# A change to a kernel

A Trainium2 kernel in Tile. Each change is traced through the code before it is run; then its result is given, and at the end why.

## The inputs

From the reference program:

~~~python
kernel_name = 'mk_gnn_resnorm_d1_gnn_r8_36cd62'
_drawn_inputs = setup_inputs
def setup_inputs(seed: int=0):
    np.random.seed(seed)
    _w = jnp.asarray
    def _rec_inputs():
        import jax
        import jax.numpy as jnp
        _gk = jax.random.key(seed)
        x = -0.000202 + 1 * jax.random.normal(jax.random.fold_in(_gk, 1), (12500, 128), jnp.float32)
        _s = jax.random.randint(jax.random.fold_in(_gk, 2), (100000,), 0, 12500, jnp.int32)
        _d = jax.random.randint(jax.random.fold_in(_gk, 3), (100000,), 0, 12500, jnp.int32)
        _loop = jnp.arange(12500, dtype=jnp.int32)
        src = jnp.concatenate([_s, _d, _loop])
        dst = jnp.concatenate([_d, _s, _loop])
        _o = jnp.argsort(dst, stable=True)
        src = src[_o]
        dst = dst[_o]
        edge_attr_128 = -4.21973e-05 + 0.999841 * jax.random.normal(jax.random.fold_in(_gk, 11), (212500, 128), jnp.float32)
        return (x, src, dst, edge_attr_128)
    x, src, dst, edge_attr_128 = _rec_inputs()
    def _L0_gnn_setup():
        import jax, jax.numpy as jnp
        import numpy as np
        NUM_HEADS = 8
        BN_EPS = 1e-05
        ATTN_EPS = 1e-06
        key = jax.random.key(seed)
        N, E, D = (6250, 75000, 128)
        ks = jax.random.split(key, 7)
        s = 1.0 / np.sqrt(D).astype(np.float32)
        return {'x': jax.random.normal(ks[0], (N, D), jnp.float32), 'edge_attr': jax.random.normal(ks[1], (E, D), jnp.float32), 'WQ': jax.random.normal(ks[2], (D, D), jnp.float32) * s, 'WK': jax.random.normal(ks[3], (D, D), jnp.float32) * s, 'WV': jax.random.normal(ks[4], (D, D), jnp.float32) * s, 'WE': jax.random.normal(ks[5], (D, D), jnp.float32) * s, 'bn_gamma': jnp.ones((D,), jnp.float32), 'bn_beta': jnp.zeros((D,), jnp.float32), 'edge_index': jax.random.randint(ks[6], (2, E), 0, N, dtype=jnp.int32)}
    _L0_gnn_all = _L0_gnn_setup()
    _L0_gnn_in = {k: v for k, v in _L0_gnn_all.items() if k in ('WQ', 'WK', 'WV', 'WE', 'bn_gamma', 'bn_beta')}
    del _L0_gnn_all
    return {'x': x, 'src': src, 'dst': dst, 'edge_attr_128': edge_attr_128, 'L0_gnn_WQ': _L0_gnn_in['WQ'], 'L0_gnn_WK': _L0_gnn_in['WK'], 'L0_gnn_WV': _L0_gnn_in['WV'], 'L0_gnn_WE': _L0_gnn_in['WE'], 'L0_gnn_bn_gamma': _L0_gnn_in['bn_gamma'], 'L0_gnn_bn_beta': _L0_gnn_in['bn_beta']}
def setup_inputs(seed=0):
    import zlib
    import numpy as np
    out = dict(_drawn_inputs(seed))
    spreads = {'L0_gnn_bn_gamma': (1.0, 0.2), 'L0_gnn_bn_beta': (0.0, 0.1)}
    factors = {}
    for name, (base, spread) in spreads.items():
        noise = np.random.default_rng([zlib.crc32(name.encode()), seed]).standard_normal(out[name].shape)
        drawn = base * np.exp(spread * noise) if base else spread * noise
        out[name] = jnp.asarray(drawn.astype(out[name].dtype))
    for name, factor in factors.items():
        out[name] = (out[name] * factor).astype(out[name].dtype)
    return out
~~~

## The kernel

This version passes the check below. Parts that the changes do not touch are left out, as marked.

~~~python
from contextlib import ExitStack
import concourse.bass as bass
import concourse.tile as tile
from concourse import mybir
from concourse.bass import ds
from concourse._compat import with_exitstack
F32 = mybir.dt.float32
BF16 = mybir.dt.bfloat16
U8 = mybir.dt.uint8
I32 = mybir.dt.int32
AF = mybir.ActivationFunctionType
OP = mybir.AluOpType
AX = mybir.AxisListType
ET = mybir.EngineType
P = 128
# ... lines 16 to 52 stand in the diff
    n, r = divmod(T - sum(LAST), U)
    sizes = [U] * n + [r] * (r > 0) + list(LAST)
    assert n > 1 and len(sizes) % 2 == 0
    starts = [sum(sizes[:g]) for g in range(len(sizes))]
    cuts = list(range(0, N - 64, CH)) + [N - 64, N]
    due = {}
    at = [t * N // T for t in starts]
    low = [max(0, a - MARGIN) for a in at]
    high = [min(N, a + MARGIN) for a in at]
    for j, c in enumerate(cuts[1:]):
        need = (c + (64 if c < N - CH else 24)) * T
        g = next((g for g, t in enumerate(starts) if t * N >= need), None)
        if g is not None:
            due.setdefault(g, []).append(j)
            low[g] = max(low[g], c)
    shift = [a // RING * RING - PAD + RING * wraps(a, b) for a, b in zip(low, high)]
    return sizes, starts, cuts, due, [float(a) for a in low + high + shift]
def wraps(low, high):
    return high + WN > (low // RING + 1) * RING
def col_plan(sizes):
    full = sizes.count(U) // 2
    groups, end = [], P
    while FIRST_COL + -(-end // COLS) - 1 + COL_LAG < full:
        groups.append(max(NX, FIRST_COL + -(-end // COLS) - 1 + COL_LAG))
        end += P
# ... lines 78 to 84 stand in the diff
        while g in used:
            g += 1
        if g >= full:
            return groups
        used.add(g)
# ... lines 90 to 101 stand in the diff
        if g >= full:
            return tiles, at
        used.add(g)
        tiles.append(g)
# ... lines 106 to 112 stand in the diff
    tc: tile.TileContext,
    x: bass.AP,
    xT: bass.AP,
    src: bass.AP,
    rsrc: bass.AP,
    dst: bass.AP,
    dstb: bass.AP,
    eaT: bass.AP,
# ... lines 121 to 129 left out
):
    nc = tc.nc
    N, D = out.shape
    T = src.shape[1]
    NW = dstb.shape[1]
    usizes, ustarts, cuts, due, bounds = plan(N, T)
    NG = NW // 2
    sizes = [usizes[2 * g] + usizes[2 * g + 1] for g in range(NG)]
# ... lines 138 to 143 stand in the diff
    rows = ctx.enter_context(tc.tile_pool(name="rows", bufs=1))
    lps = ExitStack()
    pps = ExitStack()
    psp = pps.enter_context(tc.tile_pool(name="psum", bufs=1, space=bass.MemoryType.PSUM))
    wp = lps.enter_context(tc.tile_pool(name="work", bufs=2))
    tps = ExitStack()
    tab = tps.enter_context(tc.tile_pool(name="table", bufs=1))
    late = []
    kvd = dram.tile([N, 2 * P], F32, name="kvd")
    full = usizes.count(U) // 2
    hT = dram.tile([P, N], F32, name="hT")
# ... lines 155 to 166 stand in the diff
        n = min(SEC, T - s * SEC)
        t = wp.tile([P, SEC], I32, name=names, bufs=2)
        if s:
            nc.sync.dma_start(t[:, :n], of[:, s * SEC:s * SEC + n])
        return t
# ... lines 172 to 174 left out
    def part(secs, e, n):
        a = e % SEC
        assert a + n <= SEC
        return secs[e // SEC][:, a:a + n]
    load_section(0)
    nc.scalar.dma_start(SRC[0][:, :nxg * G], src[:, :nxg * G])
    w_kv = consts.tile([P, 2 * P], F32, name="w_kv")
    nc.sync.dma_start(w_kv[:, :P], wk)
# ... lines 183 to 189 stand in the diff
    def load_xT(upto):
        while loaded[0] < min(upto, N):
            c = loaded[0]
            n = min(512 if c < 1024 else 1024, N - c)
# ... lines 194 to 196 left out
    base_i = consts.tile([P, NW], I32, name="base_i")
    base_at = consts.tile([1, NW], I32, name="base_at")
    w_q = consts.tile([P, P], F32, name="w_q")
    w_e = consts.tile([P, P], F32, name="w_e")
    gb = consts.tile([P, 2], F32, name="gb")
    def load_rest():
# ... lines 203 to 205 left out
        nc.scalar.dma_start(w_e, we)
        nc.scalar.dma_start(SRC[0][:, nxg * G:], src[:, nxg * G:SEC])
# ... lines 208 to 214 left out
    def xt_tile():
        if late:
            return late[0].tile([P, 4, P], F32, name="xtl", bufs=1)
        return tab.tile([P, 4, P], F32, name="xt", bufs=2)
# ... lines 219 to 225 left out
    ident = consts.tile([P, P], F32, name="ident")
    nc.vector.tensor_scalar(ident, iota_ps, piota, None, op0=OP.is_equal)
    wiota = consts.tile([P, 1], F32, name="wiota")
    nc.vector.tensor_copy(wiota[:WN], piota[:WN])
    nc.vector.tensor_scalar(wiota[WN:], piota[WN:], float(-WN), None, op0=OP.add)
    cent = consts.tile([P, P], F32, name="cent")
    nc.vector.tensor_scalar(cent, ident, -1.0 / P, None, op0=OP.add)
    ones = consts.tile([P, 1], F32, name="ones")
    nc.vector.memset(ones, 1.0)
    eps = consts.tile([P, 1], F32, name="eps")
    nc.vector.memset(eps, 1e-5)
    nc.vector.memset(hx[:, N:], 0.0)
    stats = consts.tile([P, NCH, 6], F32, name="stats")
    KV, XG, SLOT, PAIR = {}, {}, {}, {}
    free = list(range(NSLOT))
    pending = list(range(nxg, NG))
    table = [False]
# ... lines 243 to 251 stand in the diff
        KV[g] = lambda a, b, c, n=P: v[:, a:b, c:c + n]
    def gather(out, table, e):
        return nc.gpsimd.indirect_dma_start(out=out, out_offset=None, in_=table,
                                            in_offset=bass.IndirectOffsetOnAxis(ap=part(SRC, e, 1), axis=0))
    queued = []
    BY = {}
    def by(key, step):
        BY[key] = step
        return step
    def issue(n=0):
        while len(queued) > n:
            f, *a = queued.pop(0)
            f(*a)
    def pace(step):
        if queued:
            f, *a = queued.pop(0)
            tc.add_manual_dep(f(*a).ins, step.ins.name,
                              mybir.DependencyInfo(mybir.DependencyClass.Sync, mybir.DependencyReason.DATA),
                              reason="pace")
    col_tiles = col_plan(usizes)
    tot = len(col_tiles) * P
# ... lines 273 to 282 stand in the diff
    rows_in = [tc.alloc_semaphore(f"rows_in{i}") for i in range(NSEM)]
    kvb = kvd.bitcast(U8).rearrange("n d -> (n d)")
    BY_ROW = {}
    XC = {}
    nc.vector.memset(col_ids, 0)
    def load_ids(to, n, first, total, batch=ROOM):
        two = to.rearrange("p (k n) -> p k n", k=2)
        m, rest = divmod(total, 2 * n)
        for p, j, k, c, w in ((0, 0, m, 2, n), (m, 0, 1, 1, min(rest, n)), (m, 1, 1, 1, rest - n)):
            for b, a in enumerate(range(0, w, batch)):
                u = min(batch, w - a)
                if k:
                    nc.sync.dma_start(two[p:p + k, j:j + c, b * ROOM:b * ROOM + u], bass.AP(
                        tensor=rsrc.tensor, offset=rsrc.offset + first + n * (2 * p + j) + a,
# ... lines 297 to 303 stand in the diff
        for ids in (col_ids, v_ids):
            nc.vector.tensor_scalar(ids, ids, 4, HX, op0=OP.mult, op1=OP.add)
    def whole_words(at, start, last):
        return at.with_bounds(min_val=start, max_val=start + 4 * last, guaranteed_mod_val=0, out_of_modulus=4)
    def load_at(engine, ids, q, pitch, k, n, of):
        at, n = q % 2 * pitch + k * ROOM, min(of, n - k * of)
        _, offs = nc.values_load_multi_w_load_instructions(
            ids[q // 2:q // 2 + 1, at:at + n], engines=(engine,), min_val=HX,
            max_val=HX + 4 * (N - 1), skip_runtime_bounds_check_because="node ids")
        return [o.with_bounds(min_val=HX, max_val=HX + 4 * (N - 1), guaranteed_mod_val=0, out_of_modulus=4)
                for o in offs]
    def column(at):
        return hx8[:, ds(at - HX, 4)].bitcast(F32)
    OFFV = {}
    def load_v(g, k):
        q = g - FIRST_COL
        if 0 <= q < -(-tot_v // V_COLS):
            OFFV[g, k] = load_at(ET.DVE, v_ids, q, V_PITCH, k, V_COLS, V_LOAD)
    def fetch_v(g, k, a=0, n=V_LOAD):
        offs = OFFV.get((g, k), ())[a:a + n]
# ... lines 324 to 330 stand in the diff
        q = g - FIRST_COL
        if 0 <= q < -(-tot // COLS):
            OFFS[g, k] = load_at(ET.Activation, col_ids, q, PITCH, k, COLS, LOAD)
    def fetch_cols(g, k):
        for r, off in zip(range((g - FIRST_COL) * COLS + k * LOAD, tot), OFFS.get((g, k), ())):
            t = col_tiles[r // P]
            if t not in XC:
                XC[t] = late[0].tile([P, P], F32, name="xc", bufs=2)
            nc.scalar.activation(XC[t][:, r % P:r % P + 1], column(off), AF.Copy)
    def col_tile(g):
        q = (g - FIRST_COL) * COLS
# ... lines 342 to 354 stand in the diff
            d = nc.sync.dma_start(BY_ROW[k][r % P:r % P + 1, :].bitcast(U8), kvb[ds(off, 8 * P)].unsqueeze(0))
            d.then_inc(rows_in[k % NSEM], 16)
            tc.no_tile_sem_insts.add(d.ins.name)
            tc.add_to_no_dep_group(f"rows{k}", d.ins)
    def rows_out(g):
        k = (g - FIRST_ROW - ROW_LAG + 1) * SP_ROWS // P - 1
# ... lines 361 to 386 stand in the diff
        if g % 2 == 0:
            PAIR[g // 2] = free.pop(0)
            t = slot(PAIR[g // 2])
        XG[g] = t[:, (g % 2) * G * P:(g % 2 + 1) * G * P].rearrange("p (g d) -> p g d", d=P)
        for j in range(G):
            queued.append((gather, XG[g][:, j, :], x, g * G + j))
    for _ in range(11):
        f, *a = queued.pop(0)
        f(*a)
    turn = [0]
    def evac(o, i, act=None):
        turn[0] += 1
        if act or (act is None and turn[0] % 2):
            return nc.scalar.activation(o, i, AF.Copy)
        return nc.vector.tensor_copy(o, i)
    def wide():
# ... lines 403 to 409 stand in the diff
        ps = turned()
        for j in range(4):
            nc.tensor.transpose(ps[:, j, :], XG[g][:, a + j, :], ident)
        evac(XT[g, a], ps, act)
    def project(g, a, ps_kv, act=None):
        for c in (0, 2):
            ps = ps_kv()
# ... lines 417 to 423 stand in the diff
        return f(g) if 0 <= g < NG else None
    runs = []
    for w, k in enumerate(usizes):
        if runs and runs[-1][2] == k and runs[-1][1] - runs[-1][0] < RUN:
            runs[-1][1] = w + 1
        else:
            runs.append([w, w + 1, k])
    def rel(e, n):
        return part(REL, e, n).bitcast(F32)
    def vw(r, as_int=False):
        a = part(REL, ustarts[r[0]], (r[1] - r[0]) * r[2])
# ... lines 435 to 437 left out
    base_f = consts.tile([P, NW], F32, name="base_f")
    lim = consts.tile([P, NW], F32, name="lim")
    keep = consts.tile([P, NG], F32, name="keep")
    carry = consts.tile([P, NG], F32, name="carry")
# ... lines 442 to 455 left out
    def locate_ring():
# ... lines 457 to 462 left out
        at, by = line(0), line(1)
        nc.vector.tensor_tensor(at, at, base_f[0:1, :], op=OP.max)
        nc.vector.tensor_tensor(at, at, by, op=OP.min)
        by = line(2)
        nc.vector.tensor_tensor(ring_i, at, by, op=OP.subtract)
        nc.vector.tensor_scalar(ring_i, ring_i, 4, RX, op0=OP.mult, op1=OP.add)
        nc.vector.tensor_tensor(at, at, base_f[0:1, :], op=OP.not_equal)
        nc.vector.memset(bad[:, len(runs):], 0.0)
        nc.vector.tensor_reduce(bad[0:1, len(runs):], at, axis=AX.X, op=OP.add)
    def locate():
        nc.vector.tensor_copy(base_f, base_i)
        nc.vector.tensor_scalar(base_at, base_i[0:1, :], 4, HX, op0=OP.mult, op1=OP.add)
        nc.vector.tensor_sub(lim[:, :NW - 1], base_f[:, 1:], base_f[:, :NW - 1])
        nc.vector.memset(lim[:, NW - 1:], float(P))
        of = lim.rearrange("p (g h) -> p g h", h=2)
        for h in (0, 1):
            r = slice(h * WN, (h + 1) * WN)
            nc.vector.tensor_scalar(keep[r], of[r, :, h], wiota[r], None, op0=OP.is_gt)
        nc.vector.memset(carry[:WN], 0.0)
        nc.vector.tensor_scalar(carry[WN:], of[WN:, :, 1], wiota[WN:], None, op0=OP.is_equal)
        nc.vector.tensor_scalar(lim, lim, WN - 0.5, None, op0=OP.min)
    def place(r, later=None):
# ... lines 485 to 492 stand in the diff
                    f(*a)
            else:
                later.extend(steps)
    def turn_places(t, n):
# ... lines 497 to 503 stand in the diff
        nc.tensor.transpose(spare_ps[:n], of, ident)
    def store_places(t, n):
        row = wp.tile([P, P], U8, name="relrow", bufs=2)
        nc.vector.tensor_copy(row[:n], spare_ps[:n])
        if t + n <= full * G:
            for h in (0, 1):
                nc.scalar.dma_start(relT[h, t // 2:(t + n) // 2, :], row[h * n // 2:(h + 1) * n // 2])
        else:
            assert t >= full * G
            nc.scalar.dma_start(rel_end[t - full * G:t - full * G + n, :], row[:n])
    placing = []
    def place_step(of):
        if placing and placing[0][0] == of:
# ... lines 517 to 519 left out
    def places(h, g, n):
        return bass.AP(tensor=relT.tensor, offset=relT.offset + (h * full + g) * U * P, ap=[[0, WN], [1, n * U * P]])
# ... lines 522 to 548 left out
    def norm_scale(at=0):
# ... lines 550 to 558 left out
    def check(i):
        if i < len(runs):
# ... lines 561 to 566 left out
            if r[0] % 2 == 0 and r[2] > 1:
                first = [a[:, :n].rearrange("p (a b) k -> p a b k", b=min(n, 2))[:, :, 0, :k]
# ... lines 569 to 574 left out
        elif i == len(runs):
            t = wp.tile([P, 1], F32, name="bad1", bufs=1)
# ... lines 577 to 579 left out
            ps = spare_ps
            nc.tensor.matmul(ps[0:1, 0:1], t, ones, start=True, stop=True)
            nc.vector.tensor_copy(bad_i, ps[0:1, 0:1])
    B4 = 4 * P
    NY = -(-N // B4)
    assert B4 == CH
    XR = {}
    todo = list(range(NY - 2))
    done = set()
    def width(i):
        return min(B4, N - i * B4)
# ... lines 591 to 597 stand in the diff
    def old(i):
# ... lines 599 to 623 stand in the diff
            n = 2 if g % 2 == 0 and g + 1 < NG else 1
            _, at = nc.values_load_multi_w_load_instructions(
                base_at[0:1, 2 * g:2 * (g + n)], engines=(ET.Activation,), min_val=HX, max_val=HX + 4 * N,
                skip_runtime_bounds_check_because="node ids")
            at = [whole_words(a, HX, N) for a in at]
            for k in range(n):
                BASE[g + k] = at[2 * k:2 * k + 2]
        XW[g] = wp.tile([P, P], F32, name="xw", bufs=8)
        for h in (0, 1):
            nc.scalar.activation(XW[g][:, h * WN:(h + 1) * WN], hx8[:, ds(BASE[g][h] - HX, 4 * WN)].bitcast(F32), AF.Copy)
    def onehot(g):
        n, m = usizes[2 * g], usizes[2 * g + 1]
        k = n + m
        t = wp.tile([P, G * WN + 1], F32, name="oh", bufs=3)
        one = t[:, :k * WN].rearrange("p (a b) -> p a b", b=WN)
        OH[g] = [one[:, j, :] for j in range(k)] + [t[:, G * WN:]]
        r = rel(starts[g], k)
        nc.vector.tensor_tensor(OH[g][k], r[:, n - 1:n], lim[:, 2 * g:2 * g + 1], op=OP.is_equal)
        by(("one", g), nc.vector.tensor_tensor(one, iota_ps[:, None, :WN].to_broadcast([P, k, WN]),
                                               r[:, :, None].to_broadcast([P, k, WN]), op=OP.is_equal))
    def turned_onehot(g):
        OT[g] = wp.tile([P, U * P], F32, name="ot", bufs=2)
        if usizes[2 * g] == usizes[2 * g + 1] == U:
            by(("ot", g), nc.vector.tensor_scalar(OT[g], RB[g], wiota, None, op0=OP.is_equal))
        else:
            for h in (0, 1):
                r, m = slice(h * WN, (h + 1) * WN), usizes[2 * g + h] * P
                nc.vector.tensor_scalar(OT[g][r, :m], RB[g][r, :m], wiota[r], None, op0=OP.is_equal)
    PQ, QS = {}, {}
    def q_mm(g):
        PQ[g] = sum_ps[:, W:W + P]
        return nc.tensor.matmul(PQ[g], XW[g], w_q, start=True, stop=True)
# ... lines 656 to 692 stand in the diff
        for a, b in ranges(g, h):
            step = nc.vector.tensor_reduce(SS[g][:, a:b, :], KV[g](a, b, 0).rearrange("p t (h d) -> p t h d", d=DH),
                                           axis=AX.X, op=OP.add)
        PARTS.setdefault(g, []).append(step)
    def clip_exp(g, h=None):
        a, b = (0, nt(g)) if h is None else halves(g)[h]
        if not h:
            MSG[g] = wp.tile([P, G, W], F32, name="msg", bufs=2)
        s = SS[g][:, a:b, :]
        nc.vector.tensor_scalar(s, s, 5.0, -5.0, op0=OP.min, op1=OP.max)
        by(("exp", g), nc.scalar.activation(exp_ps(g)[:, a:b, :], s, AF.Exp))
        nc.scalar.activation(MSG[g][:, a:b, P:], s, AF.Exp)
    def message(g, h=None):
        for a, b in ranges(g, h):
            step = nc.vector.tensor_tensor(
                MSG[g][:, a:b, :P].rearrange("p t (h d) -> p t h d", d=DH),
                KV[g](a, b, P).rearrange("p t (h d) -> p t h d", d=DH),
                exp_ps(g)[:, a:b, :, None].to_broadcast([P, b - a, H, DH]), op=OP.mult)
        SENT[g] = step
# ... lines 712 to 714 left out
    def gather_sum(g):
        AGG[g] = sum_ps[:, :W]
        n, m = usizes[2 * g:2 * g + 2]
        assert min(n, m) > 1
        for j in range(max(n, m)):
# ... lines 720 to 723 left out
            for h, k in ((0, n), (1, m)):
                if j < k:
                    by(("sum", g), nc.tensor.matmul(AGG[g][h * WN:(h + 1) * WN], OH[g][h * n + j],
                                                    MSG[g][:, h * n + j, :], start=(j == 0), stop=(j == k - 1)))
    def sums_out(g):
        OS[g] = wp.tile([P, W], F32, name="os", bufs=2)
        nc.scalar.activation(OS[g], AGG[g], AF.Copy)
    def denom(g):
        RZ[g] = wp.tile([P, H], F32, name="rz", bufs=2)
        nc.vector.tensor_scalar(RZ[g], OS[g][:, P:], 1e-6, None, op0=OP.add)
    def recip(g):
        nc.vector.reciprocal(RZ[g], RZ[g])
    def attn(g):
        AT[g] = wp.tile([P, P], F32, name="at", bufs=2)
        by(("at", g), nc.vector.scalar_tensor_tensor(
            AT[g].rearrange("p (h d) -> p h d", d=DH), OS[g][:, :P].rearrange("p (h d) -> p h d", d=DH),
            keep[:, g:g + 1], RZ[g][:, :, None].to_broadcast([P, H, DH]), op0=OP.mult, op1=OP.mult))
# ... lines 741 to 747 stand in the diff
    def x_out(g):
        if g not in AT_RING:
            n = 2 if g % 2 == 0 and g + 1 < NG else 1
            _, at = nc.values_load_multi_w_load_instructions(
                ring_i[0:1, 2 * g:2 * (g + n)], engines=(ET.Activation,), min_val=RX,
                max_val=RX + 4 * (2 * PAD + RING - WN), skip_runtime_bounds_check_because="clipped")
# ... lines 754 to 756 left out
        for h in (0, 1):
            w, at, new = 2 * g + h, AT_RING[g][h], NEW[g][:, h * WN:(h + 1) * WN]
            if wraps(low[w], high[w]):
                at = whole_words(nc.s_assert_within(at, RX, RX + 4 * (2 * PAD - WN),
                                                    skip_runtime_bounds_check_because="clipped"),
                                 RX, 2 * PAD - WN)
                nc.scalar.activation(ring8[:, 4 * RING:][:, ds(at - RX, 4 * WN)].bitcast(F32), new, AF.Copy)
            nc.scalar.activation(ring8[:, ds(at - RX, 4 * WN)].bitcast(F32), new, AF.Copy)
# ... lines 765 to 772 left out
    def table_rows(b):
        t = table_tile(b // 4)
        for q in range(b, min(b + 4, NB), 2):
            ps = wide()
            m = min(2, NB - q)
            for i in range(m):
# ... lines 779 to 781 left out
                nc.tensor.matmul(ps[:n, i, :], at, w_kv, start=True, stop=True)
            fl = min(m, N // P - q)
            if fl:
                step = evac(t[:, q - b:q - b + fl, :], ps[:, :fl, :])
            if fl < m:
                nc.vector.tensor_copy(t[:n, q - b + fl, :], ps[:n, fl, :])
        full = min(4, N // P - b)
        if full == 4:
            nc.sync.dma_start(kvd[b * P:(b + 4) * P, :].rearrange("(p c) d -> p c d", c=4), t)
        elif full > 0:
            nc.sync.dma_start(kvd[b * P:(b + full) * P, :].rearrange("(c p) d -> p c d", p=P), t[:, :full, :])
        if b + 4 > N // P and N % P:
            r0 = N // P * P
            nc.sync.dma_start(kvd[r0:N, :], t[:N - r0, N // P - b, :])
        while len(queued) > max(0, nxg * G - 11 - 12 * (b // 4 + 1) // 5):
            pace(step)
# ... lines 798 to 805 stand in the diff
    first_step = NQ - len(steps) - 5
    assert first_step > 3 and max(piece) < first_step + 14
    windows = {first_step + 2: (0, 1), first_step + 8: (2, 3)}
    for q in range(NQ):
# ... lines 810 to 814 left out
        for g, a in piece.get(q, []):
            if a == 0:
                i = free.pop(0)
                kv_view(g, (i, slot(i)))
            turn_x(g, a)
        table_rows(4 * q)
        for g, a in piece.get(q, []):
# ... lines 822 to 831 left out
    load(1)
# ... lines 833 to 839 left out
    placed = {i: max(4, r[0] // 2 - 12) for i, r in enumerate(runs)}
    checks = {NG // 8: [0], NG - 6: [len(runs)]}
    for i in range(1, len(runs)):
        checks.setdefault(placed[i] + 2, []).append(i)
    assert max(placed.values()) + 2 < NG - 6
    steady[0] = True
    def bn_parts(a, b):
        for w in range(a, b):
            for j in due.get(w, []):
# ... lines 849 to 855 stand in the diff
    def part_of_x(i, ps):
        for k, m in blocks(i):
            nc.tensor.matmul(ps[:m, k, :], old(i)[:, k * P:k * P + m], cent, start=(k == 0), stop=False)
    PX = {}
    def ahead(i):
        if i in AHEAD:
            r = BANKS[i % len(BANKS)]
            PX[i] = psp.tile([P, 4, P], F32, name=r, bufs=BANKS.count(r))
# ... lines 864 to 869 left out
        recip(g)
        attn(g)
    for g in range(NG - 2):
        within(load_rel, g + 3)
# ... lines 874 to 888 stand in the diff
        within(clip_exp, g)
        within(turned_onehot, g + 2)
        if g >= 2:
            denom(g - 2)
            fetch_v(g, 0, 4, 4)
            recip(g - 2)
            fetch_v(g, 0, 8, 4)
            attn(g - 2)
        fetch_v(g, 1)
# ... lines 898 to 905 stand in the diff
        cols_mm(g)
        paced = g >= LATE + 4
        if not paced:
            issue()
        else:
# ... lines 911 to 920 stand in the diff
            if (k + 1) * LOAD < COLS:
                load_cols(g, k + 1)
            else:
                load_cols(g + 1, 0)
            if k == WINDOW_AT:
# ... lines 926 to 932 stand in the diff
        within(x_out, g - 3)
        within(q_out, g + 3)
        within(sums_out, g - 1)
        if g == 2:
            load_last()
            addresses()
        if g % (RUN // 2) == 2 and g > 2 and (g // (RUN // 2) + 1) * SEC < T:
            load_section(g // (RUN // 2) + 1)
        for i, r in enumerate(runs):
# ... lines 942 to 945 left out
        while free and todo and todo[0] in done and not pending:
            load_x()
        if g == NG - 3:
            assert done >= set(range(NPRE))
            norm_first()
        if g == LATE - 1:
            tps.close()
            late.append(tps.enter_context(tc.tile_pool(name="late", bufs=1)))
        if g == LATE - 2:
            free.append(NSLOT)
            load_kv()
    last = NG - 1
    g = last - 1
    bn_parts(2 * g - 9, 2 * g - 7)
    within_checks(g)
    within_checks(last)
    flag = [nc.values_load(bad_i[0:1, 0:1], min_val=0, max_val=1 << 20,
# ... lines 963 to 969 stand in the diff
    eh_mm(last)
# ... lines 971 to 977 stand in the diff
    clip_exp(g)
    x_out(g - 2)
    ahead(0)
    share(g - 1)
    message(g, 0)
    message(g, 1)
    while todo:
        load_x()
# ... lines 986 to 995 stand in the diff
    ahead(2)
    scores(last, 1)
    clip_exp(last, 1)
    message(last, 0)
    message(last, 1)
    nc.scalar.activation(warm, eps, AF.Sqrt)
    gather_sum(last)
# ... lines 1003 to 1005 left out
    sums_out(last)
    x_out(g)
    ahead(3)
    share(last)
    add_x(last)
    bn_parts(2 * g - 1, 2 * last + 1)
# ... lines 1012 to 1028 left out
    def last_stage(fin, bank, PX):
# ... lines 1030 to 1062 left out
        def centred(i):
            PY[i] = ps = PX[i] if i in PX else bank(i)
            c, full = i * B4, i in AHEAD
# ... lines 1066 to 1134 left out
    with tc.tile_pool(name="fin", bufs=3) as fin:
        last_stage(fin, lambda i: psp.tile([P, 4, P], F32, name=BANKS[i % 8], bufs=BANKS.count(BANKS[i % 8])), PX)
    pps.close()
    with tc.If(flag[0] != 0):
# ... lines 1139 to 1143 left out
        with tc.tile_pool(name="fin", bufs=3) as fin, \
                tc.tile_pool(name="fps", bufs=8, space=bass.MemoryType.PSUM) as fps:
            last_stage(fin, lambda i: fps.tile([P, 4, P], F32, name="ps_y", bufs=8), {})
def any_order(tc, N, T, hx, xT, src, dst, eaT, w_q, w_e, kvd, dram, ident, stats, cuts):
# ... lines 1148 to 1151 left out
    with tc.tile_pool(name="ao", bufs=1) as ap, \
            tc.tile_pool(name="ao_ps", bufs=1, space=bass.MemoryType.PSUM) as pp:
# ... lines 1154 to 1161 left out
                ps = pp.tile([P, P], F32, name="ps_q", bufs=2)
# ... lines 1163 to 1170 left out
        ea = ap.tile([P, P], F32, name="ea1")
        kv = ap.tile([P, 2 * P], F32, name="kv1")
        qe = ap.tile([P, P], F32, name="qe1")
# ... lines 1174 to 1177 left out
        with tc.For_i(0, T) as t:
# ... lines 1179 to 1191 left out
            eh = pp.tile([P, P], F32, name="ps_e1")
# ... lines 1193 to 1217 left out
            ps = pp.tile([P, P], F32, name="ps_q", bufs=2)
# ... lines 1219 to 1222 left out
def lay_out(x, src, dst, edge_attr_128, L0_gnn_WQ, L0_gnn_WK, L0_gnn_WV, L0_gnn_WE, L0_gnn_bn_gamma,
            L0_gnn_bn_beta):
    import numpy as np
    x, src, dst, ea = (np.asarray(a) for a in (x, src, dst, edge_attr_128))
    N, E = x.shape[0], src.shape[0]
    T = -(-E // P)
    sizes, starts, _, _, thr = plan(N, T)
    def tiles(a, fill):
# ... lines 1231 to 1235 left out
    eaT = np.zeros((P, T * P), np.float32)
# ... lines 1237 to 1251 left out
def kernel(**inputs):
# ... lines 1253 to 1255 left out
    N = np.asarray(inputs["x"]).shape[0]
    arrays = lay_out(**inputs)
    nc = bacc.Bacc("TRN2", target_bir_lowering=False, num_devices=1)
    args = [nc.dram_tensor(k, a.shape, mybir.dt.from_np(a.dtype), kind="ExternalInput").ap()
            for k, a in arrays.items()]
    args.append(nc.dram_tensor("out", (N, P), F32, kind="ExternalOutput").ap())
# ... lines 1262 to 1265 left out
~~~

## The check

Each version is built for the chip and then run in the instruction-level simulator with its race detector on. The run must end, and the outputs must be finite and agree with the reference within bounds. A version can fail by a data race, a semaphore race, a deadlock, NaN or inf, wrong values, a read of memory that it has not written, or a refusal by the build. The simulator fills memory that was never written with NaN and refuses most reads of bytes that still belong to an earlier tile. Tile gives a tile its slot at its first write; tiles of one tag take their slots in the order in which the code first writes them, while other ready work may be reordered; a deadlock over slots is found when the kernel is built.

## Change 1, to the kernel above

~~~diff
--- before.py
+++ after.py
@@ -16,37 +16,41 @@
 H = 8
 DH = 16
 W = P + H
-G = 8
-U = 4
+G = 12
+U = 6
+B = 4
 WN = 64
 CH = 512
-NSLOT = 8
-NX = 8
+NSLOT = 5
+NX = 6
 EARLY = 3
-RUN = 64
+RUN = 32
 ROWS = P
-LATE = 8
+LATE = 6
 RQ = 4
 SEC = RUN * U
 RING = 1024
 MARGIN = 64
 PAD = 2 * MARGIN + WN
-COLS = 64
+COLS = 104
 LOAD = 12
 V_LOAD = 12
 ROOM = 16
-PITCH = 96
-FIRST_COL = 8
+R_PITCH = 32
+PITCH = 144
+FIRST_COL = 6
 COL_LAG = 3
-EXP_AT = 2
-WINDOW_AT = 3
-SP_ROWS = 16
-FIRST_ROW = 8
+EXP_AT = 3
+WINDOW_AT = 5
+SP_ROWS = 24
+FIRST_ROW = 6
 ROW_LAG = 2
 NSEM = 6
-V_COLS = 32
-V_PITCH = 48
-HX = 18816
+V_COLS = 54
+V_PITCH = 80
+HX = 0
+FULL_BANKS = [("ps_e", (0, 1, 2, 3), "eeee"), ("ps_e", (4, 5, 6, 7), "qqee"), ("ps_e", (8, 9, 10, 11), "eeqq"),
+              ("ps_e", (4, 5, 10, 11), "eeee"), ("ps_q", (0, 1, 2, 3), "qqqq"), ("ps_q", (6, 7, 8, 9), "qqqq")]
 RX = 80608
 LAST = [3, 2]
 def plan(N, T):
@@ -78,7 +82,7 @@
     assert sorted(set(groups)) == groups
     return groups
 def row_plan(sizes):
-    full, used = sizes.count(U) // 2, set(col_plan(sizes))
+    full, used = sizes.count(U) // 2, set()
     groups, end = [], P
     while True:
         g = FIRST_ROW + -(-end // SP_ROWS) + ROW_LAG
@@ -90,12 +94,10 @@
         groups.append(g)
         end += P
 def v_plan(sizes):
-    full, used = sizes.count(U) // 2, set(col_plan(sizes) + row_plan(sizes))
+    full, used = sizes.count(U) // 2, set(row_plan(sizes))
     tiles, at, end = [], [], P
     while True:
         m = FIRST_COL + -(-end // V_COLS)
-        while (m - FIRST_COL) * COLS % P < COLS:
-            m += 1
         g = m + COL_LAG - 1
         while g in used:
             g += 1
@@ -106,7 +108,7 @@
         at.append(m)
         end += P
 def row_groups(sizes):
-    return [2 * g for g in col_plan(sizes) + row_plan(sizes) + v_plan(sizes)[0]]
+    return [2 * g for g in col_plan(sizes)] + [2 * g - 1 for g in row_plan(sizes) + v_plan(sizes)[0]]
 @with_exitstack
 def gnn_kernel(
     ctx: ExitStack,
@@ -138,6 +140,7 @@
     starts = [ustarts[2 * g] for g in range(NG)]
     NCH = len(cuts) - 1
     assert D == P and NW == len(usizes)
+    PSUM = {"ps_e": 4, "ps_q": 2}
     ctx.enter_context(tc.manual_schedule())
     consts = ctx.enter_context(tc.tile_pool(name="consts", bufs=1))
     dram = ctx.enter_context(tc.tile_pool(name="dram", bufs=1, space=bass.MemoryType.DRAM))
@@ -155,12 +158,12 @@
     assert usizes[:2 * full] == [U] * (2 * full)
     relT = dram.tile([2, full * U, P], U8, name="relT")
     rel_end = dram.tile([T - full * G, P], U8, name="rel_end")
-    small_ps = psp.tile([P, 4, P], F32, name="ps_m", bufs=1)
+    small_ps = psp.tile([P, 4 * P], F32, name="ps_m", bufs=1)
     sum_ps = psp.tile([P, 4 * P], F32, name="ps_a", bufs=1)
-    iota_ps, spare_ps = psp.tile([P, 4, P], F32, name="ps_i", bufs=1)[:, 0, :], sum_ps[:, W + P:W + 2 * P]
+    iota_ps, spare_ps = small_ps[:, 2 * P:3 * P], sum_ps[:, W + P:W + 2 * P]
     def exp_ps(g):
-        c = (g % 2) * G * H
-        return small_ps[:, 3, c:c + G * H].rearrange("p (t h) -> p t h", h=H)
+        c = 4 * P - (g % 2 + 1) * G * H
+        return small_ps[:, c:c + G * H].rearrange("p (t h) -> p t h", h=H)
     nxg = min(NX, sum(k == G for k in sizes))
     SRC, REL = {}, {}
     def section(names, s, of):
@@ -183,7 +186,7 @@
     nc.sync.dma_start(w_kv[:, P:], wv)
     col_ids = consts.tile([P, 2 * PITCH], I32, name="col_ids")
     v_ids = consts.tile([P, 2 * V_PITCH], I32, name="v_ids")
-    row_ids = consts.tile([P, 2 * SP_ROWS], I32, name="row_ids")
+    row_ids = consts.tile([P, 2 * R_PITCH], I32, name="row_ids")
     hx = consts.tile([P, N + P], F32, name="hx")
     hx8 = hx.bitcast(U8)
     loaded = [0]
@@ -243,9 +246,9 @@
     steady = [False]
     def slot(i):
         return rows.tile([P, 2 * G * P], F32, name=f"slot{i}")
-    first = slot(NSLOT).rearrange("p (h c d) -> p h c d", h=2, d=2 * P)
+    first = slot(NSLOT).rearrange("p (h c d) -> p h c d", c=B, d=2 * P)
     def table_tile(q):
-        return first[:, q % 4] if q % 4 < 2 else tab.tile([P, 4, 2 * P], F32, name="t", bufs=2)
+        return first[:, q % 6] if q % 6 < 3 else tab.tile([P, B, 2 * P], F32, name="t", bufs=3)
     def kv_view(g, t):
         SLOT[g] = t[0]
         v = t[1].rearrange("p (g d) -> p g d", d=2 * P)
@@ -273,10 +276,10 @@
     assert -(-tot // (2 * COLS)) <= P and LOAD <= ROOM and V_LOAD <= ROOM
     row_tiles = row_plan(usizes)
     tot_rows = len(row_tiles) * P
-    assert tot_rows % (2 * SP_ROWS) == 0 and row_tiles == sorted(row_tiles)
+    assert row_tiles == sorted(row_tiles)
     v_tiles, v_at = v_plan(usizes)
     tot_v = len(v_tiles) * P
-    apart = set(col_tiles + row_tiles + v_tiles)
+    apart = {(g, G - 1) for g in col_tiles} | {(g, U - 1) for g in row_tiles + v_tiles}
     nc.vector.memset(v_ids, 0)
     XV = {}
     nc.vector.memset(row_ids, 0)
@@ -297,7 +300,7 @@
                         ap=[[2 * n, k], [n, c], [1, u]]))
     def load_col_ids():
         load_ids(col_ids, COLS, 0, tot, LOAD)
-        load_ids(row_ids, SP_ROWS, tot, tot_rows)
+        load_ids(row_ids, SP_ROWS, tot, tot_rows, LOAD)
         load_ids(v_ids, V_COLS, tot + tot_rows, tot_v, V_LOAD)
     def addresses():
         nc.vector.tensor_scalar(row_ids, row_ids, 8 * P, None, op0=OP.mult)
@@ -324,7 +327,7 @@
         for r, off in zip(range((g - FIRST_COL) * V_COLS + k * V_LOAD + a, tot_v), offs):
             t = r // P
             if t not in XV:
-                XV[t] = wp.tile([P, P], F32, name="xv", bufs=2)
+                XV[t] = late[0].tile([P, P], F32, name="xv", bufs=2)
             nc.vector.tensor_copy(XV[t][:, r % P:r % P + 1], column(off))
     OFFS = {}
     def load_cols(g, k):
@@ -342,13 +345,16 @@
         return col_tiles[q // P - 1] if 0 < q // P <= len(col_tiles) and q % P < COLS else None
     def fetch_rows(g):
         q = g - FIRST_ROW
-        if not 0 <= q < tot_rows // SP_ROWS:
+        if not 0 <= q < -(-tot_rows // SP_ROWS):
             return
-        c = q % 2 * SP_ROWS
-        _, offs = nc.values_load_multi_w_load_instructions(
-            row_ids[q // 2:q // 2 + 1, c:c + SP_ROWS], engines=(ET.SP,), min_val=0,
-            max_val=(N - 1) * 8 * P, skip_runtime_bounds_check_because="node ids")
-        for r, off in enumerate(offs, q * SP_ROWS):
+        for b, c in enumerate(range(0, SP_ROWS, LOAD)):
+            at, n = q % 2 * R_PITCH + b * ROOM, min(LOAD, SP_ROWS - c)
+            _, offs = nc.values_load_multi_w_load_instructions(
+                row_ids[q // 2:q // 2 + 1, at:at + n], engines=(ET.SP,), min_val=0,
+                max_val=(N - 1) * 8 * P, skip_runtime_bounds_check_because="node ids")
+            fetch_some(range(q * SP_ROWS + c, tot_rows), offs)
+    def fetch_some(rs, offs):
+        for r, off in zip(rs, offs):
             k = r // P
             if r % P == 0:
                 BY_ROW[k] = late[0].tile([P, 2 * P], F32, name="byrow", bufs=2)
@@ -361,26 +367,27 @@
         if 0 <= k < len(row_tiles) and g == FIRST_ROW + -(-P * (k + 1) // SP_ROWS) - 1 + ROW_LAG:
             w = nc.scalar.wait_ge(rows_in[k % NSEM], 16 * P * (k // NSEM + 1))
             tc.declare_fence(w.ins, group=f"rows{k}")
-            step = nc.scalar.activation(KV[row_tiles[k]](G - 1, G, 0, 2 * P)[:, 0, :], BY_ROW[k], AF.Copy)
+            step = nc.scalar.activation(KV[row_tiles[k]](U - 1, U, 0, 2 * P)[:, 0, :], BY_ROW[k], AF.Copy)
             tc.declare_no_dep(step.ins, group=f"rows{k}", reason="the semaphore of the rows")
     PAIRS = {}
-    def cols_mm(g):
-        t = XC[col_tile(g)] if col_tile(g) is not None else XV[v_at.index(g)] if g in v_at else None
+    def cols_mm(g, v=False):
+        t = XV[v_at.index(g)] if v and g in v_at else XC[col_tile(g)] if not v and col_tile(g) is not None else None
         if t is not None:
-            PAIRS[g] = edge_bank(g).rearrange("p a b -> p (a b)")[:, :2 * P]
-            nc.tensor.matmul(PAIRS[g], t, w_kv, start=True, stop=True)
-    def cols_out(g):
-        if g in PAIRS:
-            k = col_tile(g) if col_tile(g) is not None else v_tiles[v_at.index(g)]
-            nc.scalar.activation(KV[k](G - 1, G, 0, 2 * P)[:, 0, :], PAIRS[g], AF.Copy)
+            PAIRS[g, v] = small_ps[:, :2 * P]
+            nc.tensor.matmul(PAIRS[g, v], t, w_kv, start=True, stop=True)
+    def cols_out(g, v=False):
+        if (g, v) in PAIRS:
+            k, j = (v_tiles[v_at.index(g)], U) if v else (col_tile(g), G)
+            nc.scalar.activation(KV[k](j - 1, j, 0, 2 * P)[:, 0, :], PAIRS[g, v], AF.Copy)
     def load_kv():
         while free and pending and table[0]:
             g = pending.pop(0)
             i = free.pop(0)
             kv_view(g, (i, slot(i)))
-            for j in range(sizes[g] - (g in apart)):
-                queued.append((gather, KV[g](j, j + 1, 0, 2 * P).rearrange("p a d -> p (a d)"), kvd,
-                               starts[g] + j))
+            for j in range(sizes[g]):
+                if (g, j) not in apart:
+                    queued.append((gather, KV[g](j, j + 1, 0, 2 * P).rearrange("p a d -> p (a d)"), kvd,
+                                   starts[g] + j))
             if not steady[0]:
                 issue()
     for g in range(nxg):
@@ -403,7 +410,7 @@
         t = psp.tile([P, 4, P], F32, name="ps_q", bufs=2) if turn[0] % 2 else turned()
         return t.rearrange("p (a b) d -> p a (b d)", b=2)
     def turned():
-        return psp.tile([P, 4, P], F32, name="ps_e", bufs=3)
+        return psp.tile([P, 4, P], F32, name="ps_e", bufs=PSUM["ps_e"])
     XT = {}
     def turn_x(g, a, act=None):
         XT[g, a] = xt_tile()
@@ -417,7 +424,7 @@
             for j in (0, 1):
                 nc.tensor.matmul(ps[:, j, :], XT[g, a][:, c + j, :], w_kv, start=True, stop=True)
             evac(KV[g](a + c, a + c + 2, 0, 2 * P), ps, act)
-        if a and (g % 2 or g == nxg - 1):
+        if a == G - B and (g % 2 or g == nxg - 1):
             free.append(PAIR[g // 2])
             load_kv()
     def within(f, g):
@@ -485,8 +492,8 @@
         nc.vector.tensor_copy(vw(r), vw(r, True))
         nc.vector.tensor_tensor(vw(r), vw(r), bc(base_f, r), op=OP.subtract)
         end = ustarts[r[0]] + (r[1] - r[0]) * r[2]
-        for t in range(ustarts[r[0]], end, P):
-            n = min(P, end - t)
+        for t in range(ustarts[r[0]], end, P // G * G):
+            n = min(P // G * G, end - t)
             steps = [(turn_places, t, n), (store_places, t, n)]
             if later is None:
                 for f, *a in steps:
@@ -497,7 +504,7 @@
         of = rel(t, n)
         if t + n <= full * G:
             assert t % G == n % G == 0
-            turned_of = wp.tile([P, P], F32, name="relby", bufs=1)
+            turned_of = xt_tile()[:, 0, :]
             nc.vector.tensor_copy(turned_of[:, :n].rearrange("p (h w j) -> p h w j", h=2, j=U),
                                   of.rearrange("p (w h j) -> p h w j", h=2, j=U))
             of = turned_of[:, :n]
@@ -591,7 +598,7 @@
     def load_x():
         t, a = slot(free.pop(0)), todo[0] * B4
         k = 0
-        while k < 4 and todo and todo[0] in done:
+        while k < 2 * G * P // B4 and todo and todo[0] in done:
             XR[todo.pop(0)] = t[:, k * B4:(k + 1) * B4]
             k += 1
         nc.sync.dma_start(t[:, :k * B4], hT[:, a:a + k * B4])
@@ -599,25 +606,24 @@
         return hx[:, i * B4:i * B4 + width(i)]
     def new(i):
         return XR[i] if i in XR else in_ring(i * B4, width(i))
-    EA, OH, OT, XW, BASE, MSG, QE, OS, AT, AGG = ({} for _ in range(10))
+    EA, OH, OT, XW, BASE, MSG, OS, AT, AGG = ({} for _ in range(9))
     def nt(g):
         return sizes[g]
     def halves(g):
         return [(0, usizes[2 * g]), (usizes[2 * g], nt(g))]
+    def banks(g):
+        if nt(g) == G:
+            return FULL_BANKS
+        return [(name, range(a, b), kind * (b - a)) for name, kind in (("ps_e", "e"), ("ps_q", "q"))
+                for a, b in halves(g)]
     def load(i):
-        gs = range(2 * i, min(2 * i + 2, NG))
-        if not gs:
-            return
-        t, n = wp.tile([P, 2, G, P], F32, name="ea", bufs=2), sum(nt(g) for g in gs)
-        assert nt(2 * i) == G or len(gs) == 1
-        for k, g in enumerate(gs):
-            EA[g] = t[:, k]
-        nc.sync.dma_start(t.rearrange("p c a b -> p (c a b)")[:, :n * P],
-                          eaT[:, starts[2 * i] * P:(starts[2 * i] + n) * P])
+        EA[i] = wp.tile([P, G, P], F32, name="ea", bufs=2)
+        nc.sync.dma_start(EA[i].rearrange("p a b -> p (a b)")[:, :nt(i) * P],
+                          eaT[:, starts[i] * P:(starts[i] + nt(i)) * P])
     def project_main(g):
-        half = [table_tile(2 * (g % 2) + a) for a in (0, 1)]
-        KV[g] = lambda a, b, c, n=P: half[a // 4][:, a % 4:a % 4 + b - a, c:c + n]
-        for a in (0, 4):
+        part = [table_tile(3 * (g % 2) + a) for a in range(G // B)]
+        KV[g] = lambda a, b, c, n=P: part[a // B][:, a % B:a % B + b - a, c:c + n]
+        for a in range(0, G, B):
             project(g, a, lambda: turned().rearrange("p (a b) d -> p a (b d)", b=2), True)
     def q_window(g):
         if g not in BASE:
@@ -656,37 +662,54 @@
     def q_out(g):
         QS[g] = wp.tile([P, P], F32, name="qs", bufs=2)
         nc.scalar.activation(QS[g], PQ[g], AF.Copy, scale=0.25)
-    EH = {}
-    def edge_bank(g):
-        return psp.tile([P, 4, P], F32, name="ps_e", bufs=3)
+    BANK, FACTOR = {}, {}
     def eh_mm(g):
-        EH[g] = []
-        for a, b in halves(g):
-            t = edge_bank(g)
-            for j in range(a, b):
-                by(("eh", g), nc.tensor.matmul(t[:, j - a, :], EA[g][:, j, :], w_e, start=True, stop=True))
-            EH[g].append(t)
+        BANK[g] = []
+        for name, tiles, kinds in banks(g):
+            BANK[g].append(psp.tile([P, B, P], F32, name=name, bufs=PSUM[name]))
+            for k, (j, kind) in enumerate(zip(tiles, kinds)):
+                FACTOR[kind, g, j] = BANK[g][-1][:, k, :]
+                if kind == "e":
+                    by(("eh", g), nc.tensor.matmul(FACTOR["e", g, j], EA[g][:, j, :], w_e, start=True, stop=True))
     def qe_mm(g):
-        QE[g] = [psp.tile([P, 4, P], F32, name="ps_q", bufs=2) for _ in (0, 1)]
         for j in range(U):
             for h in (0, 1):
                 if j < usizes[2 * g + h]:
                     r = slice(h * WN, (h + 1) * WN)
-                    by(("qe", g), nc.tensor.matmul(QE[g][h][:, j, :], OT[g][r, j * P:(j + 1) * P], QS[g][r],
-                                                   start=True, stop=True))
+                    by(("qe", g), nc.tensor.matmul(FACTOR["q", g, h * usizes[2 * g] + j],
+                                                   OT[g][r, j * P:(j + 1) * P], QS[g][r], start=True, stop=True))
     SENT, PARTS = {}, {}
     SS, RZ = {}, {}
     def ranges(g, h=None):
         if h is not None:
             return [halves(g)[h]]
-        return halves(g) if g < nxg and g not in SLOT else [(0, sizes[g])]
-    def products(g, hs=(0, 1)):
-        for of in (EH, QE):
-            for i in hs:
-                a, b = halves(g)[i]
-                kv = KV[g](a, b, 0)
-                step = nc.vector.tensor_tensor(kv, kv, of[g][i][:, :b - a, :], op=OP.mult)
-                PARTS.setdefault(g, []).append(step)
+        return [(a, a + B) for a in range(0, G, B)] if g < nxg and g not in SLOT else [(0, sizes[g])]
+    def in_runs(g, tiles):
+        runs = [[tiles[0], tiles[0] + 1]]
+        for j in tiles[1:]:
+            if j == runs[-1][1] and (g in SLOT or j % B):
+                runs[-1][1] += 1
+            else:
+                runs.append([j, j + 1])
+        return runs
+    def products(g, which=None):
+        for i, (_, tiles, _) in enumerate(banks(g)):
+            if which is not None and i not in which:
+                continue
+            by_k, runs = BANK[g][i][:, :len(tiles), :], in_runs(g, tiles)
+            if g in SLOT and len(runs) == 2:
+                (a, b), (c, d) = runs
+                n = b - a
+                assert c - a == G // 2 and d - c == n
+                kv = KV[g](0, G, 0).rearrange("p (h t) d -> p h t d", h=2)[:, :, a:b, :]
+                step = nc.vector.tensor_tensor(kv, kv, by_k.rearrange("p (h t) d -> p h t d", h=2), op=OP.mult)
+            else:
+                k = 0
+                for a, b in runs:
+                    kv = KV[g](a, b, 0)
+                    step = nc.vector.tensor_tensor(kv, kv, by_k[:, k:k + b - a, :], op=OP.mult)
+                    k += b - a
+            PARTS.setdefault(g, []).append(step)
     def scores(g, h=None):
         if not h:
             SS[g] = wp.tile([P, G, H], F32, name="s", bufs=1)
@@ -741,7 +764,7 @@
     NEW = {}
     def add_x(g):
         NEW[g] = ps = (psp.tile([P, 4, P], F32, name="ps_q", bufs=2)[:, 0, :] if NG - 3 <= g < NG - 1 else
-                       small_ps[:, 1, :] if g >= NG - 4 else sum_ps[:, W + P:W + 2 * P])
+                       small_ps[:, P:2 * P] if g >= NG - 4 else sum_ps[:, W + P:W + 2 * P])
         nc.tensor.matmul(ps, AT[g], ident, start=True, stop=False)
         return nc.tensor.matmul(ps, ident, XW[g], start=False, stop=True)
     AT_RING = {}
@@ -798,8 +821,8 @@
     NQ = -(-NB // 4)
     early = min(EARLY, nxg)
     piece = {}
-    for k in range(2 * early):
-        piece.setdefault(3 + k * (NQ - 4) // (2 * early), []).append((k // 2, 4 * (k % 2)))
+    for k in range(G // B * early):
+        piece.setdefault(3 + k * (NQ - 4) // (G // B * early), []).append((k // (G // B), B * (k % (G // B))))
     steps = [[(locate,)], [(place, runs[0])], [(locate_ring,)], [(q_mm, 0), (q_out, 0)],
              [(load_rel, 0)], [(load, 0)], [(load_rel, 1)], [], [], [], [(turned_onehot, 0)],
              [(turned_onehot, 1)]]
@@ -849,7 +872,7 @@
                 bn_part(j)
                 keep_h(j)
     AHEAD = [0, 1, 2, 3, 4, 5, 6, 12, 18]
-    BANKS = ["ps_e", "ps_e", "ps_e", "ps_q", "ps_q", "ps_i", "ps_a", "ps_m"]
+    BANKS = ["ps_e", "ps_e", "ps_e", "ps_e", "ps_q", "ps_q", "ps_a", "ps_m"]
     def blocks(i):
         n = width(i)
         return [(k, min(P, n - k * P)) for k in range(-(-n // P))]
@@ -874,15 +897,16 @@
         if (g + 6) % RQ == 0 and (g + 6) // RQ in quads:
             load_quad((g + 6) // RQ)
         fetch_rows(g)
-        if g % 2:
-            load((g - 1) // 2 + 2)
+        within(load, g + 2)
+        cols_mm(g, True)
         within(products, g)
-        load_v(g, 2)
+        load_v(g, 1)
         bn_parts(2 * g - 9, 2 * g - 7)
         fetch_v(g, 0, 0, 2)
         within(scores, g)
-        load_v(g, 1)
+        load_v(g, 2)
         fetch_v(g, 0, 2, 2)
+        cols_out(g, True)
         for k in range(EXP_AT):
             fetch_cols(g, k)
             load_cols(g, k + 1)
@@ -898,8 +922,8 @@
         place_step(store_places)
         late_x = g + 1 < nxg and g + 1 not in SLOT
         if late_x:
-            turn_x(g + 1, 0, True)
-            turn_x(g + 1, 4, True)
+            for a in range(0, G, B):
+                turn_x(g + 1, a, True)
             project_main(g + 1)
         within(eh_mm, g + 1)
         within(qe_mm, g + 1)
@@ -911,10 +935,13 @@
             issue(G)
         within(onehot, g + 1)
         if paced:
-            for step in (SENT[g - 1], PARTS[g][0], PARTS[g][1], PARTS[g][2], PARTS[g][4], BY["at", g - 2],
-                         BY["one", g + 1], BY["exp", g]):
+            for step in (SENT[g - 1], *PARTS[g], BY["at", g - 2], BY["one", g + 1], *((BY["ot", g + 2],) if ("ot", g + 2) in BY else ()),
+                         BY["exp", g]):
                 pace(step)
+        load_v(g, 3)
+        fetch_v(g, 2)
         within(message, g)
+        load_v(g, 4)
         load_v(g + 1, 0)
         for k in range(EXP_AT, -(-COLS // LOAD)):
             fetch_cols(g, k)
@@ -926,7 +953,8 @@
                 within(q_window, g + 4)
         cols_out(g)
         rows_out(g)
-        fetch_v(g, 2)
+        fetch_v(g, 3)
+        fetch_v(g, 4)
         within(add_x, g - 3)
         within(q_mm, g + 3)
         within(gather_sum, g - 1)
@@ -963,7 +991,7 @@
                            skip_runtime_bounds_check_because="a count")]
     denom(g - 2)
     recip(g - 2)
-    products(g, (0,))
+    products(g, (0, 1, 2))
     attn(g - 2)
     add_x(g - 3)
     issue()
@@ -971,7 +999,7 @@
     gather_sum(g - 1)
     x_out(g - 3)
     sums_out(g - 1)
-    products(g, (1,))
+    products(g, (3, 4, 5))
     qe_mm(last)
     add_x(g - 2)
     scores(g)
@@ -986,10 +1014,10 @@
     gather_sum(g)
     sums_out(g)
     onehot(last)
-    products(last, (0,))
+    products(last, (0, 2))
     scores(last, 0)
     clip_exp(last, 0)
-    products(last, (1,))
+    products(last, (1, 3))
     add_x(g - 1)
     x_out(g - 1)
     ahead(1)
~~~

### Trace

1. Hunks in order.
- Constants: G 8→12, U 4→6, B=4, NSLOT 5, NX 6, RUN 32, LATE 6, COLS 104, PITCH 144, SP_ROWS 24, R_PITCH 32, V_COLS 54, V_PITCH 80, HX 18816→0, FULL_BANKS; RX unchanged.
- row_plan, v_plan: the `used` sets shrink; row_groups gives 2g-1 for row and v tiles.
- PSUM dict; small_ps flat; iota_ps moves into small_ps; ps_i removed; exp_ps columns.
- row_ids widened; `first`, table_tile on 6 turns, tag "t" bufs 3.
- apart holds (g, tile) pairs; load_ids for rows with batch LOAD; XV moves to the late pool.
- fetch_rows in batches; rows_out to tile U-1; cols_mm writes small_ps[:, :256], cols_out reads it.
- load_kv skips; ps_e bufs 4; project frees at a == G-B.
- place chunks of 120; turned_of from xt_tile; load_x count.
- banks, load per group, project_main, eh_mm, qe_mm, products rewritten.
- add_x slice; piece; BANKS; main loop order, pacing, load_v; tail `which` lists.

2. Plan numbers. T = ceil(212500/128) = 1661. divmod(1656, 6) = (276, 0), so sizes has 276+2 = 278 entries, even. NG = 139, full = 138, the last group is 3+2 = 5 tiles, nxg = 6. SEC = 192 = 16 groups, matching `RUN // 2`. 8 runs of 32, one of 20, then [3], [2]. Place chunks of the runs of 6 tiles are 120+72 and 120, all multiples of 12.

3. PSUM count: ps_e 4 + ps_q 2 + ps_m + ps_a = 8 banks, equal to the BANKS counts. In small_ps: PAIRS 0:256, iota 256:384, exp_ps odd g: c = 512-192 = 320, columns 320:416; even g: 416:512. Does exp overwrite iota? Columns 320:384 are iota columns 64:128. `ident` reads all of iota_ps at setup, before any Exp; `onehot` reads `iota_ps[:, None, :WN]`, columns 256:320 only. Printed reads are clear of the overlap. Same-bank pairs across engines are serialised by Tile within the one tile.

4. HX. It appears as `ids*4 + HX` and as `ds(at - HX, 4)` on hx8, so the value cancels: HX is the offset that lets the register hold the tile's address directly. With HX = 0 the index is still 4*id in range; bounds become 0..4(N-1). RX cancels the same way in `ds(at - RX, ...)`. The values stay right whichever address hx takes, as long as ds is relative to the tile, which the subtraction shows.

5. FULL_BANKS factors. e tiles: bank0 0-3, bank1 6,7, bank2 8,9, bank3 4,5,10,11: all twelve once. q tiles: bank1 4,5, bank2 10,11, bank4 0-3, bank5 6-9: all twelve once. qe_mm at step j writes tile j and 6+j from two row tiles: (0,6),(1,7),(2,8),(3,9) go to banks 4 and 5, (4,10),(5,11) to banks 1 and 2. The Trainium skill, PSUM — Partial Sum Buffer, says two row tiles must not write one bank at once; each pair is split. Across steps: h=1 of j=3 is bank 5, h=0 of j=4 bank 1. Each bank sees q writes from one row tile only; banks 1, 2 also take full-array e matmuls issued earlier in eh_mm. All are start=True single matmuls, so cleared bits lose no sum.

6. products. Bank3 in SLOT: runs [4,6],[10,12]; c-a = 6 = G//2; view h,t picks tiles 4,5 and 10,11. Good. For g not in SLOT, runs break at j % 4 == 0: bank5 gives [6,8],[8,10], each within one `part`. Last group: banks e0, e1, q0, q1 with ranges (0,3),(3,5); `which` (0,2),(1,3) match; each is one run.

7. Tail halves for g = 137, in SLOT: `message(g, 0)` uses halves (0,6), contiguous slot view. products(g,(0,1,2)) releases three ps_e slots before `eh_mm(last)` needs two. qe_mm(last) needs ps_q after products (3,4,5). Then add_x takes ps_q tiles for g in 136,137; lines at 986-1016 keep their previous order with two slots.

8. Main-loop PSUM slots. Trip g: products(g) frees all six banks; late_x then runs turn_x and project on ps_e and evacuates each on ScalarE; eh_mm(g+1) then takes four ps_e. No tile is held across except BANK. cols_mm no longer takes a ps_e slot.

9. xt tag, bufs=2. For late_x (g+1 = 3,4,5, not in SLOT since early = 3): `for a in range(0, G, B): turn_x(g + 1, a, True)` makes three XT tiles before `project_main(g + 1)` reads any. late is set at the end of g == 5, late_x happens at g = 2,3,4, so `xt_tile` returns `tab.tile(..., name="xt", bufs=2)`. The diff does not touch lines 215-218, and they are printed with bufs=2. Previously two tiles, two slots. Now the third evac (ScalarE, act=True) must wait for release of XT[g+1,0], which needs project(a=0) matmuls on TensorE.

10. Can the order be rearranged? The kernel is under `tc.manual_schedule()`. In program order TensorE does transposes a=0,4,8, then project matmuls; the third transposes need only a ps_e slot (four). ScalarE: evac0, evac4, evac8 (waits on XT0 release), then project evacs. XT0 is released after four matmuls: c=0 into one ps_e tile, c=2 into another. ps_e tiles in order: T0, T4, T8, P00, P02. Slots: T0, T4 free after their evacs; T8 held until evac8; P00 and P02 need slots among the four. In rotation P00 takes the fourth slot, P02 takes T0's slot, freed by evac0. Both matmul pairs can run with no ScalarE work after evac4, XT0 releases, evac8 proceeds. Are the four slots free at that point? BANK[g] were released by products(g) on VectorE earlier. So no cycle.

11. table tiles: `first` is 2*12*128/(4*256) = 3 parts; group parity 3*(g%2)+a gives 3,4,5 (tag "t", three bufs) for g=3,5, `first` for g=4. Group 5's tiles need group 3's released by message(3) at trip 3 or 4; project_main(5) is at trip 4 after message(3) in trip 3. `first` is freed at g == LATE-2 = 4; load_kv then queues gathers into `slot(NSLOT)` as a new tile of that tag after message(4). tps closes at g = 5, after message(5).

12. late[0] use: XV and XC first at g = FIRST_COL = 6, after creation at end of g = 5. load_v(6,0) in trip 5 follows `addresses()` at g=2. V batches: 54 = 12*4+6, k 0..4, pitch 5*16 = 80. Cols: 9 batches, 144. Rows: 2 batches, 32. Each load_v(g,k) precedes fetch_v(g,k). Registers on VectorE: batches 0,1,2 live together, 36 as before.

13. PAIRS: v pair written early, copied by cols_out(g,True) before cols_mm(g) rewrites the columns. add_x uses columns 128:256 for g ≥ 135, trips ≥138, the tail. XV bufs 2: v_at m = 6+ceil(end/54) is after the last fetch. Targets KV[k] at k = m+2 or later need a slot; with 5+1 slots and groups g-? to g+4 resident, KV[g+2..3] should exist; collisions push v tiles further. Col target g+3. The slot release lines (in message) are left out.

14. SBUF: slots 6×12 KiB = 72 as before (9×8); t 12 vs 8; ea 12 vs 16; msg 13 vs 8.7; oh 9.2 vs 6.2; ot 6 vs 4. Net of these about +9 KiB, plus rel buffers not printed; the total cannot be formed.

15. Weighing. No printed line gives a certain fault. The riskiest new accesses are the third xt tile, closed by matmul pairs that need no ScalarE work after evac4, and the exp/iota overlap, closed by `[:WN]` in onehot. Remaining risks: SBUF space, slot availability, a build-time slot deadlock, unseen iota readers. Forecast is a pass, with moderate confidence.

Verdict before the run: it passes the check (chance of passing: 52 in 100).

### Result

The version deadlocked.

~~~text
DeadlockException: Deadlock detected!
Tile xc_10346 (needed by I-10347, InstActivation from kernel.py::342) is waiting for a slot of tag 'xc' (without tag= or offset=, a tile's tag is its name) of pool 'late' (bufs=2); all of that tag's slots are held by xc_8624, xc_9575.
Tile ea_11578 (needed by I-11579, InstDMACopy from kernel.py::621) is waiting for a slot of tag 'ea' (without tag= or offset=, a tile's tag is its name) of pool 'work' (bufs=2); all of that tag's slots are held by ea_10198, ea_10892.
If the tiles on a line above must be live at the same time, raise bufs= for their tag or give some of them another tag.
  line 1290, in kernel: with tile.TileContext(nc) as tc:
~~~

## Trying a fix

The activation in `fetch_cols` needs a third `xc` tile, `xc_10346`; both slots belong to `xc_8624` and `xc_9575`. `COLS` went from 64 to 104 and `EXP_AT` from 2 to 3, so at trip 18 the count `q` is 12 * 104 = 1248 = 9 * 128 + 96. Tile 8 is full but unread, tile 9 holds 96 columns, and `fetch_cols(18, 2)` reaches row 1280, the start of tile 10. `cols_mm(18)`, the last reader of tile 8, comes later. The change also put its output in `small_ps`, so by bank tracking it waits for `clip_exp(18)`, which stands behind the blocked ScalarE copy. TensorE stops there, `eh_mm(20)` never frees its tile, and `ea_11578` waits behind `ea_10198` and `ea_10892`. A repair must let three column tiles live together. A third slot does so without changing the order. `xv` and `byrow` never need three.

~~~diff
--- before.py
+++ after.py
@@ -339,5 +339,5 @@
             t = col_tiles[r // P]
             if t not in XC:
-                XC[t] = late[0].tile([P, P], F32, name="xc", bufs=2)
+                XC[t] = late[0].tile([P, P], F32, name="xc", bufs=3)
             nc.scalar.activation(XC[t][:, r % P:r % P + 1], column(off), AF.Copy)
     def col_tile(g):
~~~

With three slots, tile 10 starts while tiles 8 and 9 live, so ScalarE reaches `clip_exp(18)` and TensorE reaches `cols_mm(18)`. The same offset of 96 returns every 16 trips and again needs only three tiles. The cost is 512 bytes per partition in `late`, which likely fits where the larger `table` pool stood. The main risk is a later fault that this deadlock hid, in slots, space or the tail. Chance of passing: 72 in 100.

The patched version passed the check.

The pass confirms that three `xc` slots remove the deadlock, that the added space fits, and that this deadlock hid no other fault which the check sees. It does not show separately that the wait for `clip_exp(18)` closed the circle; the patched version was not run on a chip. The patch cures the fault, adds no order, keeps the whole change and costs 512 bytes per partition. The try's "must" is too strong: an order in which the reader of tile 8 comes ahead of the copy that starts tile 10 needs only two slots. The code shows no second place to mend.

## Why change 1 failed

Rule: a tile holds its slot from its first write until its last use, read or write, has run. A first write that finds all of its tag's slots held waits until one of the holders has had its last use, and the build deadlocks if the last use of every holder itself waits, through data, a bank or an engine's order, for something at or behind that write.

The earlier kernel was protected by `COLS = 64`: `q % P` was only 0 or 64, and the 24 columns fetched ahead of `cols_mm` never needed a third live tile. Its `cols_mm` also wrote an `edge_bank` tile, away from the bank of the Exp.

On a chip. The build stops while the instructions are being ordered, so no program exists and nothing reaches a chip.

The trace in hindsight. Step 12 visited XC but checked only pool creation and pitch: "XV and XC first at g = FIRST_COL = 6" and "Cols: 9 batches, 144". It never counted live `xc` tiles. Step 13 looked at "XV bufs 2" alone. The trace assumed without checking that two slots still suffice with a `COLS` that no longer divides 128.

The deciding lines were printed: `name="xc", bufs=2`, the test `q % P < COLS`, and the early `fetch_cols` loop ahead of `cols_mm(g)`. Listing q%128 per trip and testing, where `q % P < COLS` holds, whether q%128+36 exceeds 128 finds g = 18. Trips 7, 12 and 17 exceed it too, but there the tile before is already read or does not exist. Step 15's "No printed line gives a certain fault" therefore does not hold.

Step 3 noted that same-bank accesses in `small_ps` are serialised but did not treat that as a wait edge.

Step 13 is loose: `add_x` uses `ps_q` for 136 and 137, and `small_ps` only for 135 and 138. Its "Col target g+3" is off by one: `cols_mm` first reads a tile in trip 6+ceil(end/104), and `col_plan` gives 6+ceil(end/104)-1+3, which is g+2. Step 12's "36 as before" is also wrong: with `V_COLS = 32` the third batch held 8 columns, so the earlier count was 32. None of these slips has a part in the deadlock. The third `xt` tile and the exp/iota overlap remain in the patched version.

To carry over. When a per-trip fill count stops dividing the tile height, or more of the fill moves ahead of the reader, list the offset modulo the tile height over a full period. At each first write, count the tiles of that tag still unread against `bufs`, also for tags whose lines the diff leaves alone. Where no slot is free, check whether the last reader of the oldest tile can run without anything at or behind the waiting write: for the third `xt` tile it can, for the third `xc` tile it could not.
